# A change to a kernel

A Trainium2 kernel in raw Bass. Each change is traced through the code before it is run; then its result is given, and at the end why.

## The inputs

The reference program's inputs, by name, type and shape:

~~~text
x: float32 [50000, 64]
src: int32 [50000]
dst: int32 [50000]
edge_attr_64: float32 [50000, 64]
edge_weight: float32 [50000]
L0_gnn_W: float32 [6, 64, 64]
L0_gnn_bias: float32 [64]
L1_gnn_W1_w: float32 [64, 64]
L1_gnn_W1_b: float32 [64]
L1_gnn_W2_w: float32 [64, 64]
L1_gnn_W2_b: float32 [64]
L1_gnn_Watt_w: float32 [64, 64]
L1_gnn_Watt_b: float32 [64]
~~~

## The kernel

This version passes the check below. Parts that the changes do not touch are left out, as marked.

~~~python
from contextlib import ExitStack
import concourse.bass as bass
from concourse import mybir
from concourse.alu_op_type import AluOpType as ALU
ACT = mybir.ActivationFunctionType
AX = mybir.AxisListType
F32 = mybir.dt.float32
F16 = mybir.dt.float16
I32 = mybir.dt.int32
P = 128
D = 64
N_NODES = 50000
NT = 392
ROWS = P * NT
T = 14
NC = NT // T
PAIR = 2 * D
PAIRS = T // 2
CW = T * D
# ... lines 20 to 22 left out
ROW = 3 * D + 1
# ... lines 24 to 27 left out
ORDER = 5
HR = 4
KB = 512
# ... lines 31 to 34 left out
def steps(eng, lo, hi, step):
    with eng.Fori(0, (hi - lo) // 2) as i:
        for j in range(2):
            step(2 * i + (lo + j), (lo + j) % 2, i + (lo + j) // 2)
def one(c, step):
    step(c, c % 2, c // 2)
def build(nc, x, src, dst, dst_next, edge_w, edge_attr, W, b0, W1, b1, W2, b2, Wa, ba, out, stop=None):
    with ExitStack() as ctx:
# ... lines 43 to 46 left out
        def sem(name):
            return ctx.enter_context(nc.semaphore(name))
# ... lines 49 to 51 left out
        tables = [dram(f"segsum{k}", (TROWS, D)) for k in range(1, ORDER)]
# ... lines 53 to 58 left out
        x_pt, er_pt, out_pt = by_part(x), by_part(edge_attr), by_part(out)
        node_pt, xz_pt, htd_pt, yn_pt = by_part(node_rows), by_part(src_xz), by_part(htd_table), by_part(yn_table)
        y_pt = by_part(y_table)
        tab_pt = [by_part(t) for t in tables]
# ... lines 63 to 78 left out
        ident = sb("ident", [P, P])
# ... lines 80 to 86 left out
        zrow = sb("zrow", [P, PAIR])
        wmix = sb("wmix", [P, 6, PAIR])
        watt = sb("watt", [P, PAIR])
        w12 = sb("w12", [P, D])
# ... lines 91 to 99 left out
        gat = sb("gat", [P, 2, T, ROW])
        xbuf = sb("xbuf", [P, 2, CW])
        keep = sb("keep", [P, 2, D * T1])
        hbuf = keep[:, :, 0:CW]
        xT = sb("xT", [P, CW])
        hT = sb("hT", [P, CW])
        sq = sb("sq", [P, 2, CW])
        run = sb("run", [P, 2, D * T1])
        sout = sb("sout", [P, 2, CW])
# ... lines 109 to 111 left out
        fixp = sb("fixp", [P, ORDER + 1, PAIR])
        fixT = sb("fixT", [P, P])
        yfix = sb("yfix", [P, PAIR])
        yall = sb("yall", [P, NT * D])
        early = [NT * D]
        def early_room(n):
            early[0] -= n
            return yall[:, early[0]:early[0] + n]
# ... lines 120 to 123 left out
        wraw = early_room(6 * PAIR).rearrange("p (k d) -> p k d", k=6)
        wa_raw = early_room(PAIR)
# ... lines 126 to 129 left out
        def room(n):
            spare[0] += n
            return yall[:, spare[0] - n:spare[0]]
        xzb = room(2 * T * PAIR).rearrange("p (b t d) -> p b t d", b=2, t=T)
        erb = room(2 * CW).rearrange("p (b c) -> p b c", b=2)
        htb = room(2 * CW).rearrange("p (b c) -> p b c", b=2)
        ub = room(2 * CW).rearrange("p (b c) -> p b c", b=2)
        thb = room(2 * CW).rearrange("p (b c) -> p b c", b=2)
        ob = room(2 * CW).rearrange("p (b c) -> p b c", b=2)
        spb = room(2 * T * PAIR).rearrange("p (b t d) -> p b t d", b=2, t=T)
# ... lines 140 to 150 left out
        first_yn = room(PAIR)
        fz = room(16)
        psA = ps("psA", [P, 2 * KB])
        psB = ps("psB", [P, 2 * KB])
        psC = ps("psC", [P, 2 * KB])
        psD = ps("psD", [P, 2 * KB])
        def rows3(ap):
            return ap.rearrange("p (t d) -> p t d", d=D)
        def scanned(b, lo_=1, hi_=T1):
            return run[:, b, :].rearrange("p (d t) -> p t d", t=T1)[:, lo_:hi_, :]
        def last_scanned(b):
            return run[:, b, :].rearrange("p (d t) -> p d t", t=T1)[:, :, T]
        def expand(rows, b, out_):
# ... lines 164 to 169 stand in the diff
        s_const = sem("constants_set")
        s_load = sem("inputs_loaded")
        s_wload = sem("weights_loaded")
        s_prep = sem("prep_steps")
        s_pe0 = sem("prep_products")
# ... lines 175 to 192 left out
        s_linu = sem("linear_used")
# ... lines 194 to 198 left out
        s_relay = sem("sums_by_row_made")
        s_fsum = sem("first_segment_sums")
        s_sub = sem("older_product_subtracted")
        s_prev = [sem(f"older_product_loaded{b}") for b in range(2)]
        s_str = sem("product_transposed")
# ... lines 204 to 213 stand in the diff
        s_fixst = sem("fix_rows_stored")
# ... lines 215 to 221 stand in the diff
        s_vin = sem("fill_start_made")
        s_vins = sem("fill_start_steps")
        s_ysel = sem("segment_ends_selected")
        s_fill = sem("fill_steps")
        s_u = sem("l0_sum_made")
        s_x1 = sem("x1_made")
# ... lines 228 to 235 stand in the diff
        s_q = sem("score_terms_made")
        s_d = sem("score_steps")
# ... lines 238 to 245 stand in the diff
        s_fgot = sem("first_sums_gathered")
        s_yn = sem("update_table_ready")
        s_nl = [sem(f"node_xz_loaded{b}") for b in range(2)]
        s_sp = sem("sum_and_product_made")
        s_utr = sem("update_transposed")
# ... lines 251 to 257 stand in the diff
        block = ctx.enter_context(nc.Block())
        @block.sync
        def _(sp):
            sp.dma_start(src_i[:], src.rearrange("(p t) -> p t", t=NT)).then_inc(s_load, 16)
            sp.dma_start(dst_i[:], dst.rearrange("(p t) -> p t", t=NT)).then_inc(s_load, 16)
# ... lines 263 to 266 left out
                for h in range(2):
                    sp.dma_start(wraw[h * D:(h + 1) * D, k, h * D:(h + 1) * D], W[k]).then_inc(s_wload, 16)
            for h in range(2):
                sp.dma_start(wa_raw[h * D:(h + 1) * D, h * D:(h + 1) * D], Wa).then_inc(s_wload, 16)
            sp.dma_start(w12_raw[:, 0:D], W1).then_inc(s_wload, 16)
            sp.dma_start(w12_raw[:, D:2 * D], W2).then_inc(s_wload, 16)
            for j, b in enumerate((b0, ba, b1, b2)):
                sp.dma_start(brow[:, j, :], b.rearrange("(a d) -> a d", a=1)).then_inc(s_wload, 16)
            for t in tables:
                sp.dma_start(t[EMPTY:EMPTY + P, :], zrow[:, 0:D]).then_inc(s_zero, 16)
            sp.dma_start(y_table[EMPTY:EMPTY + P, :], zrow[:, 0:D]).then_inc(s_zero, 16)
            sp.dma_start(yn_table[EMPTY:EMPTY + P, :], zrow[:]).then_inc(s_zero, 16)
            def load_x(c, b, n):
                if not isinstance(c, int):
                    sp.wait_ge(s_xc, c - 1)
                    sp.sem_inc(s_turn)
                    sp.wait_ge(s_rowx, 3 * (c - 1))
                sp.dma_start(rows3(xbuf[:, b, :]), x_pt[:, cols(c), :]).then_inc(s_xin[b], 16)
            def store_row(c, b, n):
                sp.wait_ge(s_rowx, 3 * (c + 1))
                sp.sem_inc(s_turn)
                sp.wait_ge(s_linu, c + 2)
                sp.dma_start(node_pt[:, cols(c), :], gat[:, b]).then_inc(s_row, 16)
                sp.wait_ge(s_row, (c + 1) * 16)
                sp.sem_inc(s_rowfree)
            sp.sem_inc(s_rowfree, 2)
# ... lines 293 to 297 left out
            steps(sp, 0, NC - 2, row_step)
            one(NC - 2, store_row)
            one(NC - 1, store_row)
            sp.sem_inc(s_node)
            for k in range(1, ORDER + 1):
                g0 = (k - 1) * NC
                def load(c, b, n):
# ... lines 305 to 310 stand in the diff
                        sp.dma_start(rows3(xbuf[:, b, :]), tab_pt[k - 3][:, cols(c), :]).then_inc(s_prev[b], 16)
                def store(c, b, n):
                    if k < 3:
                        sp.wait_ge(s_relay, g0 + c + 1)
                        sp.sem_inc(s_turn)
                    elif k < ORDER:
# ... lines 317 to 337 stand in the diff
                one(NC - 2, store)
                one(NC - 1, store)
                if k < ORDER:
# ... lines 341 to 346 stand in the diff
            sp.dma_start(yn_table[FIX:FIX + P, 0:D], yfix[:, 0:D]).then_inc(s_fixst, 16)
            sp.dma_start(y_table[FIX:FIX + P, :], yfix[:, 0:D]).then_inc(s_fixst, 16)
            sp.wait_ge(s_fixst, (ORDER + 1) * 16)
            sp.wait_ge(s_yst, NC * 32)
            sp.wait_ge(s_zero, 16 * (ORDER + 1))
# ... lines 352 to 368 stand in the diff
                    sp.sem_inc(s_turn)
                sp.dma_start(xzb[:, b], xz_pt[:, cols(c), :]).then_inc(s_nl[b], 16)
            def load_edges(c, b, n):
                if not isinstance(c, int):
                    sp.wait_ge(s_linu, 2 * NC + c)
                    sp.sem_inc(s_turn)
                sp.dma_start(rows3(erb[:, b, :]), er_pt[:, cols(c), :]).then_inc(s_ld[b], 16)
                if not isinstance(c, int):
                    sp.wait_ge(s_q, c - 1)
                    sp.sem_inc(s_turn)
                sp.dma_start(rows3(htb[:, b, :]), htd_pt[:, cols(c), :]).then_inc(s_lh[b], 16)
# ... lines 380 to 393 stand in the diff
            one(0, load_edges)
            one(1, load_edges)
            steps(sp, 0, NC - 2, source_step)
            one(NC - 2, store_neighbours)
            one(NC - 1, store_neighbours)
            sp.wait_ge(s_fin, N_FIN)
            sp.dma_start(yn_table[FIX:FIX + P, D:PAIR], yfix[:, D:PAIR]).then_inc(s_fixst, 16)
            def load_nodes(c, b, n):
                if not isinstance(c, int):
                    sp.wait_ge(s_x1, 2 * NC + c - 1)
                    sp.sem_inc(s_turn)
                sp.dma_start(xzb[:, b], node_pt[:, cols(c), 0:2 * D]).then_inc(s_nl[b], 16)
# ... lines 406 to 425 stand in the diff
            g.memset(ident[:], 0.0).then_inc(s_const, 1)
            g.memset(ones[:], 1.0).then_inc(s_const, 1)
            g.memset(wraw, 0.0).then_inc(s_const, 1)
            g.memset(wa_raw, 0.0).then_inc(s_const, 1)
            g.memset(zrow[:], 0.0).then_inc(s_const, 1)
            g.memset(zeros_h, 0.0).then_inc(s_const, 1)
            g.memset(eps_c[:], EPS).then_inc(s_const, 1)
            g.iota(iota_i, [[1, NT]], base=0, channel_multiplier=0).then_inc(s_const, 1)
            g.iota(pidx_i[:], [[0, 1]], base=0, channel_multiplier=1).then_inc(s_const, 1)
            pool.wait_ge(s_const, 9)
            g.affine_select(out=ident[:], in_=ident[:], compare_op=ALU.not_equal, fill=1.0, base=0,
                            pattern=[[-1, P]], channel_multiplier=1).then_inc(s_const, 1)
            g.affine_select(out=below[:], in_=ones[:], compare_op=ALU.is_gt, fill=0.0, base=0,
                            pattern=[[1, P]], channel_multiplier=-1).then_inc(s_const, 1)
            g.affine_select(out=above[:], in_=ones[:], compare_op=ALU.is_gt, fill=0.0, base=0,
                            pattern=[[-1, P]], channel_multiplier=1).then_inc(s_const, 1)
            pool.wait_ge(s_prep, N_REP)
            def row_parts(c, b, n):
                pool.wait_ge(s_rowfree, c + 1)
                pool.wait_ge(s_xin[b], 16 * (n + 1))
                pool.sem_inc(s_started)
                g.tensor_copy(gat[:, b, :, RREP], lo[:, cols(c)]).then_inc(s_rowx, 1)
                g.tensor_copy(gat[:, b, :, RX:RX + D], rows3(xbuf[:, b, :])).then_inc(s_rowx, 1)
                pool.wait_ge(s_h, c + 1)
                pool.sem_inc(s_started)
                g.tensor_copy(gat[:, b, :, RH:RH + D], rows3(hbuf[:, b, :])).then_inc(s_rowx, 1)
            steps(pool, 0, NC, row_parts)
# ... lines 453 to 459 stand in the diff
                    pool.sem_inc(s_started)
                    for t in range(T):
                        g.indirect_dma_start(gat[:, b, t, 0:width], None, table,
                                             bass.IndirectOffsetOnAxis(ap=idx[:, b, t:t + 1], axis=0)
                                             ).then_inc(s_got[b], 16)
# ... lines 465 to 499 stand in the diff
                    pool.wait_ge(s_sp, 2 * (c - 1))
            pool.wait_ge(s_yn, 1)
            gathers((ORDER + 2) * NC, PAIR, yn_table, rep_i, freed_nodes)
        @block.scalar
        def _(act):
# ... lines 505 to 508 left out
            def node_tail(c, b, n):
# ... lines 510 to 513 left out
                a.copy(hT[:], psC[:, 0:CW]).then_inc(s_bcp, 1)
                act.wait_ge(s_lin, c + 1)
                act.wait_ge(s_rowfree, c + 1)
                a.copy(gat[:, b, :, RZ:RZ + D], rows3(psD[:, 0:CW])).then_inc(s_linu, 1)
# ... lines 518 to 521 left out
            act.sem_inc(s_linu)
            one(0, square)
            one(0, node_step)
            steps(act, 1, NC - 1, node_step)
            one(NC - 1, node_tail)
            for k in range(1, ORDER + 1):
                g0 = (k - 1) * NC
                def keep_of(c, b, n):
                    if not (k == 1 and isinstance(c, int)):
                        act.wait_ge(s_scan, 2 * (g0 + c - 1))
                    expand(same[:, bass.ds(c, 1), :].rearrange("p a t -> p (a t)"), b, keep[:, b, :]
                           ).then_inc(s_keep, 1)
# ... lines 534 to 540 stand in the diff
                def step(c, b, n):
                    copy(c, b, n)
                    keep_of(c + 2, b, n + 1)
                if k == 1:
                    act.wait_ge(s_node, 1)
                one(0, keep_of)
                one(1, keep_of)
                steps(act, 0, NC - 2, step)
                one(NC - 2, copy)
                one(NC - 1, copy)
                act.wait_ge(s_fixm, 3 * k - 1)
                a.copy(fixT[:], psC[:, P:2 * P]).then_inc(s_fixa, 1)
            if stop == "y":
                return
            def copy_x1(seq, b):
                act.wait_ge(s_ftr, seq + 1)
                a.copy(xT[:], psA[:, 0:CW]).then_inc(s_fcp, 1)
            def squares(seq, b):
                act.wait_ge(s_cen, seq + 1)
                a.activation(sq[:, b, :], psB[:, 0:CW], ACT.Square).then_inc(s_sq, 1)
            def deviations(seq, b):
                act.wait_ge(s_var, NC + seq + 1)
                a.activation(stat[:, b, 3, :], stat[:, b, 2, :], ACT.Sqrt, bias=eps_c[:], scale=1.0 / D
                             ).then_inc(s_sd, 1)
            def copy_h(seq, b):
                act.wait_ge(s_btr, NC + seq + 1)
                a.copy(hT[:], psC[:, 0:CW]).then_inc(s_bcp, 1)
            def target_tail(c, b, n):
                deviations(c, b)
# ... lines 570 to 576 stand in the diff
                deviations(c, b)
                squares(c + 1, 1 - b)
                target_out(c, b, n)
            copy_x1(0, 0)
            squares(0, 0)
            one(0, target_step)
# ... lines 583 to 590 stand in the diff
            def tanh(c, b):
                act.wait_ge(s_linu, 2 * NC + c + 2)
                a.activation(thb[:, b, :], ub[:, b, :], ACT.Tanh).then_inc(s_th, 1)
            def exponentials(c, b):
                act.wait_ge(s_d, 12 * c + 7)
                a.activation(ab[:, b], ab[:, b], ACT.Exp).then_inc(s_exp, 1)
# ... lines 597 to 607 stand in the diff
            tanh(NC - 1, 1)
            exponentials(NC - 1, 1)
            act.wait_ge(s_fin, F_MAX)
            a.activation(wts, masked, ACT.Exp, bias=fz[:, 3:4]).then_inc(s_fina, 1)
            a.activation(fz[:, 4:5], fz[:, 0:1], ACT.Exp, bias=fz[:, 3:4]).then_inc(s_fina, 1)
# ... lines 613 to 632 stand in the diff
            pe.wait_ge(s_const, N_CONST)
            pe.wait_ge(s_prep, N_IOTA)
            m.matmul(psA[:, 0:NT], zeros_h, iota_h, start=True, stop=False)
            with pe.Fori(0, NT // HR) as i:
                for j in range(HR):
                    pe.wait_ge(s_hot, 2 * HR * i + 2 * (j + 1))
                    m.matmul(psA[:, 0:NT], onehot[:, j, 0:P], onehot[:, j, P:], start=False, stop=False
                             ).then_inc(s_hot_free, 1)
            m.matmul(psA[:, 0:NT], zeros_h, iota_h, start=False, stop=True).then_inc(s_count, 1)
# ... lines 642 to 644 left out
            m.matmul(psD[:, 0:P], ones[:], diag[:], start=True, stop=True).then_inc(s_pe0, 1)
            pe.wait_ge(s_prep, N_DIAG2)
            m.matmul(psD[:, KB:KB + P], ones[:], diag[:], start=True, stop=True).then_inc(s_pe0, 1)
            pe.wait_ge(s_wload, 16 * N_WLOAD)
            m.transpose(psC[:, 0:P], wa_raw, ident[:]).then_inc(s_pe0, 1)
            m.transpose(psC[:, P:P + D], w12_raw, ident[0:D, 0:D]).then_inc(s_pe0, 1)
            pe.wait_ge(s_prep, N_PREP)
            def bias_rows(ps_, j, stop=False):
                for q in range(2):
                    n = min(KB, CW - q * KB)
                    m.matmul(ps_[:, q * KB:q * KB + n], ones[0:1, :],
                             brow[:, j, :].unsqueeze(1).to_broadcast([1, n // D, D]), start=True, stop=False)
            def linear_h(c, b, n):
                pe.wait_ge(s_h, c + 1)
                for j in range(PAIRS):
                    i_ = m.transpose(psC[:, j * P:(j + 1) * P], hbuf[:, b, j * P:(j + 1) * P], ident[:])
                i_.then_inc(s_btr, 1)
                pe.wait_ge(s_linu, c + 1)
                bias_rows(psD, 0)
                pe.wait_ge(s_bcp, c + 1)
                for j in range(PAIRS):
                    i_ = m.matmul(psD[:, j * P:(j + 1) * P], hT[:, j * P:(j + 1) * P], wmix[:, 0, :],
                                  start=False, stop=(j % 4 == 3 or j == PAIRS - 1))
                i_.then_inc(s_lin, 1)
            steps(pe, 0, NC, linear_h)
            for k in range(1, ORDER + 1):
                g0 = (k - 1) * NC
                def y_part(c, b, n):
                    if k < 3:
                        pe.wait_ge(s_relay, g0 + c + 1)
                    else:
                        pe.wait_ge(s_sub, (k - 3) * NC + c + 1)
                    for j in range(PAIRS):
                        i_ = m.transpose(psA[:, j * P:(j + 1) * P], sout[:, b, j * P:(j + 1) * P], ident[:])
                    i_.then_inc(s_str, 1)
                    pe.wait_ge(s_yadd, g0 + c + 1)
                    pe.wait_ge(s_scp, g0 + c + 1)
                    part = (psB, psD)[b]
                    for j in range(PAIRS):
                        i_ = m.matmul(part[:, j * P:(j + 1) * P], xT[:, j * P:(j + 1) * P], wmix[:, k, :],
                                      start=True, stop=True)
                    i_.then_inc(s_ymm, 1)
                steps(pe, 0, NC, y_part)
                pe.wait_ge(s_scan, 2 * k * NC)
                m.matmul(psC[:, 0:D], carry_in[:], last_scanned(1), start=True, stop=True
                         ).then_inc(s_fixm, 1)
                pe.wait_ge(s_fixv, 3 * k - 1)
                m.transpose(psC[:, P:2 * P], fixp[:, k, :], ident[:]).then_inc(s_fixm, 1)
                pe.wait_ge(s_fixa, k)
                m.matmul(psC[:, 2 * P:3 * P], fixT[:], wmix[:, k, :], start=True, stop=True
# ... lines 695 to 697 left out
            pe.wait_ge(s_fixv, 3 * ORDER)
            m.matmul(psC[:, 0:D], v_from[:], yfix[:, 0:D], start=True, stop=True).then_inc(s_vin, 1)
            def front_transpose(seq, b):
                pe.wait_ge(s_x1, seq + 1)
                for j in range(PAIRS):
                    i_ = m.transpose(psA[:, j * P:(j + 1) * P], xbuf[:, b, j * P:(j + 1) * P], ident[:])
                i_.then_inc(s_ftr, 1)
            def front_center(seq, b):
                pe.wait_ge(s_fcp, seq + 1)
                pe.wait_ge(s_h, NC + seq)
                for j in range(PAIRS):
                    i_ = m.matmul(psB[:, j * P:(j + 1) * P], xT[:, j * P:(j + 1) * P], center[:],
                                  start=True, stop=True)
                i_.then_inc(s_cen, 1)
            def attention_map(seq, b):
                pe.wait_ge(s_h, NC + seq + 1)
                for j in range(PAIRS):
                    i_ = m.transpose(psC[:, j * P:(j + 1) * P], hbuf[:, b, j * P:(j + 1) * P], ident[:])
                i_.then_inc(s_btr, 1)
                pe.wait_ge(s_linu, NC + seq + 1)
                bias_rows(psD, 1)
                pe.wait_ge(s_bcp, NC + seq + 1)
                for j in range(PAIRS):
                    i_ = m.matmul(psD[:, j * P:(j + 1) * P], hT[:, j * P:(j + 1) * P], watt[:],
                                  start=False, stop=(j % 4 == 3 or j == PAIRS - 1))
                i_.then_inc(s_lin, 1)
# ... lines 724 to 731 left out
            steps(pe, 1, NC - 1, target_step)
# ... lines 733 to 737 left out
            steps(pe, 0, NC, source_step)
            pe.wait_ge(s_fin, F_DIAG)
            m.matmul(psC[:, 0:P], ones[:], diag[:], start=True, stop=True).then_inc(s_finm, 1)
            pe.wait_ge(s_fina, 2)
            m.transpose(psC[:, P:2 * P], wts, ident[:]).then_inc(s_finm, 1)
            pe.wait_ge(s_fin, F_WTS)
# ... lines 744 to 760 stand in the diff
                front_transpose(2 * NC + c + 1, 1 - b)
                front_center(2 * NC + c + 1, 1 - b)
                update_map(c, b)
            front_transpose(2 * NC, 0)
            front_center(2 * NC, 0)
            one(0, update_step)
            steps(pe, 1, NC - 1, update_step)
            update_map(NC - 1, 1)
        @block.vector
        def _(dve):
# ... lines 771 to 773 left out
            def prep(i_, wait=True):
                i_.then_inc(s_prep, 1)
# ... lines 776 to 789 left out
            dve.sem_inc(s_hot_free, HR)
# ... lines 791 to 798 left out
            prep(v.tensor_copy(hi[:], psA[:, 0:NT]))
# ... lines 800 to 840 left out
            prep(v.tensor_scalar(diag[:], ident[:], dstf[:, 0:1], None, ALU.mult))
            assert done[0] == N_DIAG1
            dve.wait_ge(s_pe0, 2)
            prep(v.tensor_scalar(diag[:], ident[:], dstf[:, NT - 1:NT], None, ALU.mult))
            assert done[0] == N_DIAG2
            prep(v.scalar_tensor_tensor(out=carry_in[:], in0=psD[:, 0:P], scalar=dstf[:, NT - 1:NT],
                                        in1=below[:], op0=ALU.is_equal, op1=ALU.mult))
            dve.wait_ge(s_pe0, 3)
            prep(v.scalar_tensor_tensor(out=carry_to[:], in0=psD[:, KB:KB + P], scalar=dstf[:, 0:1],
# ... lines 850 to 863 left out
            prep(v.tensor_copy(watt[:], psC[:, 0:P]))
            prep(v.tensor_copy(w12[:], psC[:, P:P + D]))
            prep(v.tensor_tensor(brow[:, 2, :], brow[:, 2, :], brow[:, 3, :], ALU.add))
            prep(v.tensor_copy(center[:], ident[:]))
# ... lines 868 to 870 left out
            prep(v.memset(run[:], 0.0))
            prep(v.memset(fseg[:], 0.0))
            assert done[0] == N_PREP, done[0]
            def centered(c, b, n):
                dve.wait_ge(s_xin[b], 16 * (n + 1))
                v.tensor_reduce(stat[:, b, 0, :], rows3(xbuf[:, b, :]), AX.X, ALU.add).then_inc(s_mean, 1)
# ... lines 877 to 879 left out
                if not isinstance(c, int):
                    dve.wait_ge(s_btr, c - 1)
                    dve.wait_ge(s_rowx, 3 * (c - 1))
                v.tensor_tensor(rows3(hbuf[:, b, :]), rows3(xbuf[:, b, :]), over_d(stat[:, b, 1, :]),
                                ALU.add).then_inc(s_xc, 1)
            def inverse_deviation(seq, b):
                dve.wait_ge(s_sq, seq + 1)
                v.tensor_reduce(stat[:, b, 2, :], rows3(sq[:, b, :]), AX.X, ALU.add).then_inc(s_var, 1)
# ... lines 888 to 890 left out
            def normed(c, b, n):
                inverse_deviation(c, b)
                v.scalar_tensor_tensor(out=rows3(hbuf[:, b, :]), in0=rows3(hbuf[:, b, :]), scalar=0.0,
# ... lines 894 to 900 left out
            steps(dve, 1, NC - 1, node_step)
            one(NC - 1, normed)
            def scan_start(seq, b):
                v.tensor_copy(run[:, b, :].rearrange("p (d t) -> p d t", t=T1)[:, :, 0], last_scanned(1 - b)
                              ).then_inc(s_scan, 1)
            def scan(seq, b, keep_):
                dve.wait_ge(s_scan, 2 * seq + 1)
                v.tensor_tensor_scan(run[:, b, :], keep_, run[:, b, :], 0.0, ALU.mult, ALU.add).then_inc(s_scan, 1)
                dve.wait_ge(s_scan, 2 * seq + 2)
            fs = [0]
            def fseg_step(i_):
                i_.then_inc(s_fseg, 1)
# ... lines 913 to 924 stand in the diff
                    if k == 1:
                        at = RH
                        v.tensor_copy(hi[:, cols(c)], gat[:, b, :, RREP]).then_inc(s_vins, 1)
                    if k < 3 and not (k == 1 and isinstance(c, int)):
                        dve.wait_ge(s_relay, g0 + c - 1)
                    v.tensor_tensor(scanned(b), gat[:, b, :, at:at + D], over_d(weight[:, cols(c)]),
                                    ALU.mult).then_inc(s_gread, 1)
                    scan_start(g0 + c, b)
                    dve.wait_ge(s_gread, g0 + c + 1)
                    dve.wait_ge(s_keep, g0 + c + 1)
                    scan(g0 + c, b, keep[:, b, :])
# ... lines 936 to 942 stand in the diff
                                    ALU.mult).then_inc(s_fsum, 1)
                    dve.wait_ge(s_fsum, 3 * (g0 + c) + 1)
                    v.tensor_reduce(fpart[:], sq[:, b, :].rearrange("p (t d) -> p d t", d=D), AX.X, ALU.add).then_inc(s_fsum, 1)
                    dve.wait_ge(s_fsum, 3 * (g0 + c) + 2)
                    v.tensor_tensor(fseg[:], fseg[:], fpart[:], ALU.add).then_inc(s_fsum, 1)
                    dve.wait_ge(s_fsum, 3 * (g0 + c) + 3)
                def y_add(c, b, n):
                    dve.wait_ge(s_ymm, g0 + c + 1)
                    part = (psB, psD)[b][:, 0:CW]
                    y = yall[:, bass.ds(c * CW, CW)]
# ... lines 953 to 961 left out
                steps(dve, 1, NC - 1, step)
# ... lines 963 to 965 left out
                v.tensor_tensor(fixp[:, k, 0:D], psC[:, 0:D], fseg[:], ALU.add).then_inc(s_fixv, 1)
                if k < 3:
                    v.tensor_copy(fixp[:, k, D:PAIR], psC[:, 0:D]).then_inc(s_fixv, 1)
                else:
                    v.tensor_tensor(fixp[:, k, D:PAIR], psC[:, 0:D], fixp[:, k - 2, D:PAIR], ALU.subtract
# ... lines 971 to 978 left out
                if k == 1:
                    v.tensor_copy(yfix[:], psC[:, 2 * P:3 * P]).then_inc(s_fixv, 1)
                else:
                    v.tensor_tensor(yfix[:], psC[:, 2 * P:3 * P], yfix[:], ALU.add).then_inc(s_fixv, 1)
# ... lines 983 to 985 left out
            v.tensor_scalar(cfill[:], yfix[:, D:PAIR], ends_in[:], None, ALU.mult).then_inc(s_ysel, 1)
            dve.wait_ge(s_vin, 1)
            v.tensor_copy(vinit[:], psC[:, 0:D]).then_inc(s_vins, 1)
            dve.wait_ge(s_vins, NC + 1)
            dve.wait_ge(s_ysel, 1)
            got6 = ORDER * NC // 2
            def x1_of(seq, b, z_rows, x_rows, y_rows):
                v.tensor_tensor(rows3(xbuf[:, b, :]), y_rows, z_rows, ALU.add).then_inc(s_u, 1)
                dve.wait_ge(s_u, seq + 1)
                v.scalar_tensor_tensor(out=rows3(xbuf[:, b, :]), in0=rows3(xbuf[:, b, :]), scalar=0.0,
                                       in1=x_rows, op0=ALU.max, op1=ALU.add).then_inc(s_x1, 1)
            def h1_of(seq, b):
                inverse_deviation(NC + seq, b)
                v.scalar_tensor_tensor(out=rows3(hbuf[:, b, :]), in0=rows3(psB[:, 0:CW]), scalar=0.0,
                                       in1=over_d(stat[:, b, 0, :]), op0=ALU.max, op1=ALU.mult
                                       ).then_inc(s_h, 1)
            def fill(c, b, n):
                at = (NC - 1) - c
                filled = sout[:, b, :]
                v.tensor_tensor(rows3(filled), rows3(yall[:, bass.ds(at * CW, CW)]), over_d(last[:, cols(at)]),
                                ALU.mult).then_inc(s_ysel, 1)
                dve.wait_ge(s_ysel, c + 2)
                base = 2 * T * c
                def fill_step(s):
# ... lines 1010 to 1012 left out
                    elif isinstance(c, int) and c == 0:
                        after = vinit[:]
                    else:
                        after = sout[:, 1 - b, 0:D]
# ... lines 1017 to 1027 left out
                for s in range(1, T):
                    dve.wait_ge(s_fill, base + max(2 * (s - 1), 1))
                    fill_step(s)
                    carry_step(s - 1)
                dve.wait_ge(s_fill, base + 2 * T - 2)
                carry_step(T - 1)
                dve.wait_ge(s_fill, base + 2 * T)
                dve.wait_ge(s_got[b], 16 * T * (got6 + n + 1))
                x1_of(c, b, gat[:, b, :, RZ:RZ + D], gat[:, b, :, RX:RX + D], rows3(xbuf[:, b, :]))
# ... lines 1037 to 1041 left out
            steps(dve, 1, NC - 1, target_step)
# ... lines 1043 to 1050 left out
            got7 = (ORDER + 1) * NC // 2
            got8 = (ORDER + 2) * NC // 2
            def source_x1(c, b, n):
                dve.wait_ge(s_nl[b], 16 * (n + 1))
                dve.wait_ge(s_got[b], 16 * T * (got7 + n + 1))
                x1_of(NC + c, b, xzb[:, b, :, D:PAIR], xzb[:, b, :, 0:D], gat[:, b, :, 0:D])
            def add_attributes(c, b, n):
                dve.wait_ge(s_lin, 2 * NC + c + 1)
                dve.wait_ge(s_ld[b], 16 * (n + 1))
                v.tensor_tensor(ub[:, b, :], psD[:, 0:CW], erb[:, b, :], ALU.add).then_inc(s_linu, 1)
            def scores(c, b, n):
# ... lines 1062 to 1068 left out
                v.tensor_reduce(s1, rows3(ub[:, b, :]), AX.X, ALU.add).then_inc(s_d, 1)
# ... lines 1070 to 1075 left out
                v.tensor_tensor_scan(mx, restart[:, cols(c)], s3, m_all[:, bass.ds(c * T, 1)],
                                     ALU.add, ALU.max).then_inc(s_d, 1)
                dve.wait_ge(s_d, d0 + 4)
                v.tensor_tensor(s1, m_all[:, cols(c)], mx, ALU.subtract).then_inc(s_d, 1)
# ... lines 1080 to 1082 left out
            def sums(c, b, n):
# ... lines 1084 to 1086 left out
                scan_start(ORDER * NC + c, b)
# ... lines 1088 to 1090 left out
                v.tensor_tensor(scanned(b), rows3(hbuf[:, b, :]), over_d(ab[:, b, 1, :]),
# ... lines 1092 to 1095 left out
                dve.wait_ge(s_d, d0 + 2)
                v.tensor_scalar(s1, den, 1e-9, None, ALU.add).then_inc(s_d, 1)
                dve.wait_ge(s_d, d0 + 3)
                v.reciprocal(s1, s1).then_inc(s_d, 1)
                dve.wait_ge(s_hw, c + 1)
# ... lines 1101 to 1117 stand in the diff
            one(0, source_x1)
            one(0, source_h)
            one(0, source_step)
            steps(dve, 1, NC - 1, source_step)
            one(NC - 2, scores)
# ... lines 1123 to 1127 left out
            def fin_step(i_):
                i_.then_inc(s_fin, 1)
# ... lines 1130 to 1133 left out
            fin_step(v.tensor_scalar(diag[:], ident[:], m_all[:, NT:NT + 1], None, ALU.mult))
# ... lines 1135 to 1144 left out
            fin_step(v.tensor_tensor(wts, psC[:, 0:P], carry_to[:], ALU.mult))
# ... lines 1146 to 1151 left out
            fin_step(v.tensor_copy(wtsT, psC[:, P:2 * P]))
# ... lines 1153 to 1156 left out
            fin_step(v.tensor_tensor(d_all, psC[:, 2 * P + D:2 * P + D + 1], d_first, ALU.add))
# ... lines 1158 to 1160 left out
            fin_step(v.tensor_scalar(fseg[:], first_yn[:, D:PAIR], d_own, None, ALU.mult))
            fin_step(v.scalar_tensor_tensor(out=fseg[:], in0=fseg[:], scalar=e_first,
                                            in1=psC[:, 2 * P:2 * P + D], op0=ALU.mult, op1=ALU.add))
            fin_step(v.tensor_scalar(yfix[:, D:PAIR], fseg[:], d_all, None, ALU.mult))
            assert fin[0] == N_FIN
            def node_x1(c, b, n):
                dve.wait_ge(s_nl[b], 16 * (NC // 2 + n + 1))
                dve.wait_ge(s_got[b], 16 * T * (got8 + n + 1))
                x1_of(2 * NC + c, b, xzb[:, b, :, D:PAIR], xzb[:, b, :, 0:D], gat[:, b, :, 0:D])
            def node_h(c, b, n):
                h1_of(2 * NC + c, b)
                dve.wait_ge(s_h, 3 * NC + c + 1)
                v.tensor_tensor(spb[:, b, :, 0:D], rows3(hbuf[:, b, :]), gat[:, b, :, D:PAIR],
                                ALU.add).then_inc(s_sp, 1)
                v.tensor_tensor(spb[:, b, :, D:PAIR], rows3(hbuf[:, b, :]), gat[:, b, :, D:PAIR],
                                ALU.mult).then_inc(s_sp, 1)
            def result(c, b, n):
# ... lines 1178 to 1196 stand in the diff
def kernel(**inputs):
    import numpy as _np
    import concourse.bacc as _bacc
    from concourse import mybir as _mybir
    from concourse.bass_utils import run_bass_kernel_spmd as _run
# ... lines 1202 to 1211 left out
    after = _np.full(ROWS, N_NODES + 1, given['dst'].dtype)
# ... lines 1213 to 1224 left out
~~~

## The check

Each version is built for the chip and then run in the instruction-level simulator with its race detector on. The run must end, and the outputs must be finite and agree with the reference within bounds. A version can fail by a data race, a semaphore race, a deadlock, NaN or inf, wrong values, a read of memory that it has not written, or a refusal by the build. The simulator fills memory that was never written with NaN and refuses most reads of bytes that still belong to an earlier tile.

## Change 1, to the kernel above

~~~diff
--- before.py
+++ after.py
@@ -164,6 +164,9 @@
             return nc.scalar.copy(out_.rearrange("p (d t) -> p d t", t=T1), rows.unsqueeze(1).to_broadcast([P, D, T1]))
         def over_d(ap):
             return ap.unsqueeze(2).to_broadcast([P, T, D])
+        def stored_before(eng, sem2, c, b, n, base=0):
+            if base or not isinstance(c, int) or c >= 2:
+                eng.wait_ge(sem2[b], 16 * (base + n))
         def cols(c):
             return bass.ds(c * T, T)
         s_turn = sem("sp_turns")
@@ -204,10 +207,8 @@
         s_scp = sem("product_transpose_copied")
         s_ymm = sem("y_part_made")
         s_yadd = sem("y_part_added")
-        s_tst = sem("table_chunk_stored")
-        s_tfree = sem("table_slot_free")
-        s_xz = sem("xz_chunk_stored")
-        s_xzfree = sem("xz_slot_free")
+        s_tst = [sem(f"table_chunk_stored{b}") for b in range(2)]
+        s_xz = [sem(f"xz_chunk_stored{b}") for b in range(2)]
         s_fixm = sem("fix_products")
         s_fixv = sem("fix_steps")
         s_fixa = sem("fix_transpose_copied")
@@ -215,7 +216,7 @@
         s_pass = sem("table_ready")
         s_zero = sem("zero_rows_stored")
         s_yst = sem("y_chunk_stored")
-        s_out = sem("out_stored")
+        s_out = [sem(f"out_stored{b}") for b in range(2)]
         s_repi = sem("source_reps_ready")
         s_idx = sem("indices_staged")
         s_fseg = sem("first_sum_steps")
@@ -228,8 +229,7 @@
         s_ftr = sem("x1_transposed")
         s_fcp = sem("x1_transpose_copied")
         s_cen = sem("x1_centered")
-        s_ht = sem("target_rows_stored")
-        s_htfree = sem("target_slot_free")
+        s_ht = [sem(f"target_rows_stored{b}") for b in range(2)]
         s_ld = [sem(f"edge_rows_loaded{b}") for b in range(2)]
         s_lh = [sem(f"target_rows_loaded{b}") for b in range(2)]
         s_th = sem("tanh_made")
@@ -238,8 +238,7 @@
         s_exp = sem("exponentials_made")
         s_hw = sem("weighted_h_made")
         s_nb = sem("neighbour_sum_made")
-        s_nbst = sem("neighbour_sum_stored")
-        s_nbfree = sem("neighbour_slot_free")
+        s_nbst = [sem(f"neighbour_sum_stored{b}") for b in range(2)]
         s_fin = sem("attention_fix_steps")
         s_finm = sem("attention_fix_products")
         s_fina = sem("attention_fix_exponentials")
@@ -251,7 +250,6 @@
         s_ucp = sem("update_transpose_copied")
         s_slope = sem("leaky_slope_made")
         s_o = sem("output_made")
-        s_ofree = sem("output_slot_free")
         N_CONST, N_LOAD = 12, 4
         N_WLOAD = 2 * 6 + 2 + 2 + 4
         inv = 1.0 / NT
@@ -305,6 +303,7 @@
                     if k >= 3:
                         if not isinstance(c, int):
                             sp.wait_ge(s_sub, (k - 3) * NC + c - 1)
+                            sp.sem_inc(s_turn)
                         elif k > 3:
                             sp.wait_ge(s_sub, (k - 3) * NC - 1 + c)
                             sp.sem_inc(s_turn)
@@ -317,21 +316,16 @@
                         sp.wait_ge(s_sub, (k - 3) * NC + c + 1)
                         sp.sem_inc(s_turn)
                     if k < ORDER:
-                        sp.dma_start(tab_pt[k - 1][:, cols(c), :], rows3(sout[:, b, :])).then_inc(s_tst, 16)
+                        sp.dma_start(tab_pt[k - 1][:, cols(c), :], rows3(sout[:, b, :])).then_inc(s_tst[b], 16)
                     if k == 1:
-                        sp.dma_start(xz_pt[:, cols(c), :], gat[:, b, :, 0:2 * D]).then_inc(s_xz, 16)
-                        sp.wait_ge(s_xz, (c + 1) * 16)
-                        sp.sem_inc(s_xzfree)
-                    if k < ORDER:
-                        sp.wait_ge(s_tst, (g0 + c + 1) * 16)
-                        sp.sem_inc(s_tfree)
-                    else:
+                        sp.dma_start(xz_pt[:, cols(c), :], gat[:, b, :, 0:2 * D]).then_inc(s_xz[b], 16)
+                    if k == ORDER:
                         sp.wait_ge(s_yadd, g0 + c + 3)
                         sp.dma_start(yn_pt[:, cols(c), 0:D], rows3(yall[:, bass.ds(c * CW, CW)])).then_inc(s_yst, 16)
                         sp.dma_start(y_pt[:, cols(c), :], rows3(yall[:, bass.ds(c * CW, CW)])).then_inc(s_yst, 16)
                 def step(c, b, n):
+                    load(c + 2, b, n + 1)
                     store(c, b, n)
-                    load(c + 2, b, n + 1)
                 one(0, load)
                 one(1, load)
                 steps(sp, 0, NC - 2, step)
@@ -341,6 +335,8 @@
                     sp.wait_ge(s_fixv, 3 * k - 1)
                     sp.dma_start(tables[k - 1][FIX:FIX + P, :], fixp[:, k, 0:D]).then_inc(s_fixst, 16)
                     sp.wait_ge(s_fixst, k * 16)
+                    for b in range(2):
+                        sp.wait_ge(s_tst[b], 16 * k * (NC // 2))
                     sp.wait_ge(s_zero, 16 * (ORDER + 1))
                     sp.sem_inc(s_pass)
             sp.wait_ge(s_fixv, 3 * ORDER)
@@ -352,17 +348,16 @@
             sp.sem_inc(s_pass)
             if stop == "y":
                 for p in range(1):
-                    sp.dma_start(out.rearrange("(p t) d -> p (t d)", t=NT), yall[:]).then_inc(s_out, 16)
-                    sp.wait_ge(s_out, 16)
+                    sp.dma_start(out.rearrange("(p t) d -> p (t d)", t=NT), yall[:]).then_inc(s_out[0], 16)
+                    sp.wait_ge(s_out[0], 16)
                 return
-            sp.sem_inc(s_htfree, 2)
             def store_target(c, b, n):
                 sp.wait_ge(s_linu, NC + c + 2)
                 sp.sem_inc(s_turn)
-                sp.dma_start(htd_pt[:, cols((NC - 1) - c), :], rows3(run[:, b, 0:CW])).then_inc(s_ht, 16)
-                sp.wait_ge(s_ht, (c + 1) * 16)
-                sp.sem_inc(s_htfree)
+                sp.dma_start(htd_pt[:, cols((NC - 1) - c), :], rows3(run[:, b, 0:CW])).then_inc(s_ht[b], 16)
             steps(sp, 0, NC, store_target)
+            for b in range(2):
+                sp.wait_ge(s_ht[b], 16 * (NC // 2))
             def load_xz(c, b, n):
                 if not isinstance(c, int):
                     sp.wait_ge(s_x1, NC + c - 1)
@@ -380,14 +375,11 @@
             def store_neighbours(c, b, n):
                 sp.wait_ge(s_nb, c + 1)
                 sp.sem_inc(s_turn)
-                sp.dma_start(yn_pt[:, cols(c), D:PAIR], rows3(sout[:, b, :])).then_inc(s_nbst, 16)
-                sp.wait_ge(s_nbst, (c + 1) * 16)
-                sp.sem_inc(s_nbfree)
+                sp.dma_start(yn_pt[:, cols(c), D:PAIR], rows3(sout[:, b, :])).then_inc(s_nbst[b], 16)
             def source_step(c, b, n):
                 load_xz(c + 2, b, n + 1)
                 load_edges(c + 2, b, n + 1)
                 store_neighbours(c, b, n)
-            sp.sem_inc(s_nbfree, 2)
             sp.wait_ge(s_vins, NC + 2)
             one(0, load_xz)
             one(1, load_xz)
@@ -406,20 +398,19 @@
             def store_out(c, b, n):
                 sp.wait_ge(s_o, c + 1)
                 sp.sem_inc(s_turn)
-                sp.dma_start(out_pt[:, cols(c), :], rows3(sout[:, b, :])).then_inc(s_out, 16)
-                sp.wait_ge(s_out, (c + 1) * 16)
-                sp.sem_inc(s_ofree)
+                sp.dma_start(out_pt[:, cols(c), :], rows3(sout[:, b, :])).then_inc(s_out[b], 16)
             def update_io(c, b, n):
+                load_nodes(c + 2, b, n + 1)
                 store_out(c, b, n)
-                load_nodes(c + 2, b, n + 1)
             one(0, load_nodes)
             one(1, load_nodes)
             sp.wait_ge(s_fixst, (ORDER + 2) * 16)
             sp.sem_inc(s_yn)
-            sp.sem_inc(s_ofree, 2)
             steps(sp, 0, NC - 2, update_io)
             one(NC - 2, store_out)
             one(NC - 1, store_out)
+            for b in range(2):
+                sp.wait_ge(s_out[b], 16 * (NC // 2))
         @block.gpsimd
         def _(pool):
             g = nc.gpsimd
@@ -453,7 +444,7 @@
             pool.wait_ge(s_node, 1)
             def gathers(g0, width, table, indices, freed, at=lambda c: c):
                 def chunk(c, b, n):
-                    freed(c)
+                    freed(c, b, n)
                     pool.sem_inc(s_started)
                     g.tensor_copy(idx[:, b, :], indices[:, cols(at(c))]).then_inc(s_idx, 1)
                     pool.wait_ge(s_idx, g0 + c + 1)
@@ -465,35 +456,37 @@
                 one(0, chunk)
                 one(1, chunk)
                 steps(pool, 2, NC, chunk)
-            def freed1(c):
+            def freed1(c, b, n):
                 if not isinstance(c, int):
                     pool.wait_ge(s_gread, c - 1)
-                    pool.wait_ge(s_xzfree, c - 1)
+                    stored_before(pool, s_xz, c, b, n)
             gathers(0, ROW, node_rows, src_i, freed1)
-            pool.wait_ge(s_xzfree, NC)
+            for b in range(2):
+                pool.wait_ge(s_xz[b], 16 * (NC // 2))
             for k in range(2, ORDER + 1):
                 pool.wait_ge(s_pass, k - 1)
                 if k == 2:
                     pool.wait_ge(s_repi, 1)
-                def freed(c):
+                def freed(c, b, n):
                     pool.wait_ge(s_gread, (k - 1) * NC + c - 1)
                 gathers((k - 1) * NC, D, tables[k - 2], reps_i, freed)
             if stop == "y":
                 return
-            def freed_targets(c):
+            def freed_targets(c, b, n):
                 if isinstance(c, int):
                     pool.wait_ge(s_gread, ORDER * NC + c - 1)
                 else:
                     pool.wait_ge(s_x1, c - 1)
             gathers(ORDER * NC, ROW, node_rows, dst_i, freed_targets, at=lambda c: (NC - 1) - c)
-            def freed_sources(c):
+            def freed_sources(c, b, n):
                 pool.wait_ge(s_x1, NC + c - 1)
             pool.wait_ge(s_pass, ORDER)
             gathers((ORDER + 1) * NC, D, y_table, reps_i, freed_sources)
-            pool.wait_ge(s_nbfree, NC + 2)
+            for b in range(2):
+                pool.wait_ge(s_nbst[b], 16 * (NC // 2))
             g.indirect_dma_start(first_yn, None, yn_table[0:ROWS, :],
                                  bass.IndirectOffsetOnAxis(ap=first_row[:], axis=0)).then_inc(s_fgot, 16)
-            def freed_nodes(c):
+            def freed_nodes(c, b, n):
                 if isinstance(c, int):
                     pool.wait_ge(s_x1, 2 * NC + c - 1)
                 else:
@@ -534,7 +527,7 @@
                 def copy(c, b, n):
                     if k < 3:
                         act.wait_ge(s_scan, 2 * (g0 + c + 1))
-                        act.wait_ge(s_tfree, g0 + c + 1)
+                        stored_before(act, s_tst, c, b, n, (k - 1) * (NC // 2))
                         a.copy(rows3(sout[:, b, :]), scanned(b)).then_inc(s_relay, 1)
                     act.wait_ge(s_str, g0 + c + 1)
                     a.copy(xT[:], psA[:, 0:CW]).then_inc(s_scp, 1)
@@ -570,7 +563,7 @@
             def target_out(c, b, n):
                 copy_h(c, b)
                 act.wait_ge(s_lin, NC + c + 1)
-                act.wait_ge(s_htfree, c + 1)
+                stored_before(act, s_ht, c, b, n)
                 a.copy(run[:, b, 0:CW], psD[:, 0:CW]).then_inc(s_linu, 1)
             def target_step(c, b, n):
                 copy_x1(c + 1, 1 - b)
@@ -583,8 +576,7 @@
             steps(act, 1, NC - 1, target_step)
             deviations(NC - 1, 1)
             target_out(NC - 1, 1, 0)
-            def source_front(c, b):
-                copy_x1(NC + c, b)
+            def source_norm(c, b):
                 squares(NC + c, b)
                 deviations(NC + c, b)
                 copy_h(NC + c, b)
@@ -597,11 +589,13 @@
                 act.wait_ge(s_d, 12 * c + 8)
                 expand(decay[:, b, :], b, dx[:, b, :]).then_inc(s_keep, 1)
             def source_step(c, b, n):
+                copy_x1(NC + c + 1, 1 - b)
                 if not (isinstance(c, int) and c == 0):
                     exponentials(c - 1, 1 - b)
-                source_front(c + 1, 1 - b)
+                source_norm(c + 1, 1 - b)
                 tanh(c, b)
-            source_front(0, 0)
+            copy_x1(NC, 0)
+            source_norm(0, 0)
             one(0, source_step)
             steps(act, 1, NC - 1, source_step)
             exponentials(NC - 2, 0)
@@ -613,20 +607,20 @@
             def update_out(c, b, n):
                 for q in range(2):
                     act.wait_ge(s_utr, 2 * c + q + 1)
-                    a.copy(hT[:], psC[:, 0:CW]).then_inc(s_ucp, 1)
+                    a.copy((hT, xT)[q][:], (psC, psA)[q][:, 0:CW]).then_inc(s_ucp, 1)
                 act.wait_ge(s_lin, 3 * NC + c + 1)
                 a.mul(ob[:, b, :], psD[:, 0:CW], 0.2).then_inc(s_slope, 1)
+            def update_norm(c, b, n):
+                copy_x1(2 * NC + c, b)
+                squares(2 * NC + c, b)
+                deviations(2 * NC + c, b)
             def update_step(c, b, n):
-                copy_x1(2 * NC + c + 1, 1 - b)
-                deviations(2 * NC + c, b)
-                squares(2 * NC + c + 1, 1 - b)
+                update_norm(c + 1, 1 - b, n + b)
                 update_out(c, b, n)
-            copy_x1(2 * NC, 0)
-            squares(2 * NC, 0)
+            one(0, update_norm)
             one(0, update_step)
             steps(act, 1, NC - 1, update_step)
-            deviations(3 * NC - 1, 1)
-            update_out(NC - 1, 1, 0)
+            one(NC - 1, update_out)
         @block.tensor
         def _(pe):
             m = nc.tensor
@@ -744,17 +738,18 @@
             m.matmul(psC[:, 2 * P:2 * P + D + 1], wtsT, nd, start=True, stop=True).then_inc(s_finm, 1)
             pe.wait_ge(s_fin, N_FIN)
             def update_map(c, b):
-                pe.wait_ge(s_sp, 2 * (c + 1))
                 pe.wait_ge(s_linu, 3 * NC + c + 1)
                 bias_rows(psD, 2)
+                pe.wait_ge(s_sp, 2 * (c + 1))
                 for q in range(2):
                     for j in range(PAIRS):
-                        i_ = m.transpose(psC[:, j * P:(j + 1) * P], spb[:, b, q * PAIRS + j, :], ident[:])
+                        i_ = m.transpose((psC, psA)[q][:, j * P:(j + 1) * P], spb[:, b, q * PAIRS + j, :], ident[:])
                     i_.then_inc(s_utr, 1)
+                for q in range(2):
                     pe.wait_ge(s_ucp, 2 * c + q + 1)
                     for j in range(PAIRS):
                         t = q * PAIRS + j
-                        i_ = m.matmul(psD[:, t * D:(t + 1) * D], hT[:, j * P:(j + 1) * P], w12[:],
+                        i_ = m.matmul(psD[:, t * D:(t + 1) * D], (hT, xT)[q][:, j * P:(j + 1) * P], w12[:],
                                       start=False, stop=(t % 8 == 7 or t == T - 1))
                 i_.then_inc(s_lin, 1)
             def update_step(c, b, n):
@@ -913,12 +908,12 @@
                 fs[0] += 1
                 dve.wait_ge(s_fseg, fs[0])
             dve.sem_inc(s_yadd, 2)
-            dve.sem_inc(s_tfree, 2)
             for k in range(1, ORDER + 1):
                 g0 = (k - 1) * NC
                 weight = w1 if k < 3 else w2
                 if k == ORDER:
-                    dve.wait_ge(s_tfree, (ORDER - 1) * NC + 2)
+                    for b in range(2):
+                        dve.wait_ge(s_tst[b], 16 * (ORDER - 1) * (NC // 2))
                 def product(c, b, n):
                     dve.wait_ge(s_got[b], 16 * T * ((k - 1) * NC // 2 + n + 1))
                     at = 0
@@ -936,7 +931,7 @@
                     if k >= 3:
                         dve.wait_ge(s_prev[b], 16 * ((k - 3) * NC // 2 + n + 1))
                         if k < ORDER:
-                            dve.wait_ge(s_tfree, g0 + c + 1)
+                            stored_before(dve, s_tst, c, b, n, (k - 1) * (NC // 2))
                         v.tensor_tensor(rows3(sout[:, b, :]), scanned(b), rows3(xbuf[:, b, :]), ALU.subtract
                                         ).then_inc(s_sub, 1)
                     v.tensor_tensor(rows3(sq[:, b, :]), scanned(b), over_d(last_first[:, cols(c)]),
@@ -1101,17 +1096,16 @@
                 dve.wait_ge(s_keep, ORDER * NC + c + 1)
                 scan(ORDER * NC + c, b, dx[:, b, :])
                 dve.wait_ge(s_d, d0 + 4)
-                dve.wait_ge(s_nbfree, c + 1)
+                stored_before(dve, s_nbst, c, b, n)
                 v.tensor_tensor(rows3(sout[:, b, :]), scanned(b), over_d(s1), ALU.mult
                                 ).then_inc(s_nb, 1)
                 v.tensor_copy(sc[:, b, 2, 0:1], s1[:, 0:1]).then_inc(s_d, 1)
             def source_h(c, b, n):
                 h1_of(NC + c, b)
             def source_step(c, b, n):
+                source_x1(c + 1, 1 - b, n + b)
                 if not (isinstance(c, int) and c == 0):
                     scores(c - 1, 1 - b, n + b - 1)
-                source_x1(c + 1, 1 - b, n + b)
-                if not (isinstance(c, int) and c == 0):
                     sums(c - 1, 1 - b, n + b - 1)
                 source_h(c + 1, 1 - b, n)
                 add_attributes(c, b, n)
@@ -1178,19 +1172,19 @@
                 dve.wait_ge(s_slope, c + 1)
                 v.tensor_tensor(ob[:, b, :], psD[:, 0:CW], ob[:, b, :], ALU.max).then_inc(s_linu, 1)
                 dve.wait_ge(s_linu, 3 * NC + c + 2)
-                dve.wait_ge(s_ofree, c + 1)
+                stored_before(dve, s_out, c, b, n)
                 v.tensor_tensor(sout[:, b, :], ob[:, b, :], xbuf[:, b, :], ALU.add).then_inc(s_o, 1)
             def update_step(c, b, n):
-                if not (isinstance(c, int) and c == 0):
-                    result(c - 1, 1 - b, n)
-                node_x1(c + 1, 1 - b, n + b)
+                result(c - 2, b, n - 1)
+                node_x1(c, b, n)
                 node_h(c, b, n)
-            dve.wait_ge(s_nbfree, NC + 2)
-            one(0, node_x1)
-            one(0, update_step)
-            steps(dve, 1, NC - 1, update_step)
+            for b in range(2):
+                dve.wait_ge(s_nbst[b], 16 * (NC // 2))
+            for c in range(2):
+                one(c, node_x1)
+                one(c, node_h)
+            steps(dve, 2, NC, update_step)
             one(NC - 2, result)
-            one(NC - 1, node_h)
             one(NC - 1, result)
 _INS = ['x', 'src', 'dst', 'dst_next', 'edge_weight', 'edge_attr_64', 'L0_gnn_W', 'L0_gnn_bias', 'L1_gnn_W1_w',
         'L1_gnn_W1_b', 'L1_gnn_W2_w', 'L1_gnn_W2_b', 'L1_gnn_Watt_w', 'L1_gnn_Watt_b']
~~~

### Trace

1. Hunks in order.
 - `stored_before(eng, sem2, c, b, n, base)` is added; it waits `sem2[b] >= 16*(base+n)`.
 - `s_tst`, `s_xz`, `s_out`, `s_ht` and `s_nbst` become per-slot pairs; their `*free` semaphores go.
 - SP, products: load moves ahead of store, the waits after each store go, and each pass ends on `s_tst[b]`.
 - SP, targets, neighbours, outputs: the same, with final waits on `s_ht` and `s_out`.
 - Pool: `freed` takes `b, n`; `s_xz` and `s_nbst` guard `gat` and `yn_table`.
 - ACT: guards on `sout` and `run`; `copy_x1` is hoisted in the source phase; the update phase uses `xT` and psA for q=1.
 - PE: `update_map` uses psC/psA and hT/xT.
 - DVE: guards on `sout`; `source_x1` moves ahead of `scores`; the update loop becomes result(c-2), x1(c), h(c).

2. Constants: NT=392, T=14, NC=28, so NC//2=14 stores per slot per phase. `steps(eng, 1, 27, ...)` gives c=1 (b=1, n=0), c=2 (b=0, n=1), up to c=26 (b=0, n=13). `one` gives n=c//2. With n=c//2, slot b has had exactly n earlier stores in the phase, so `16*n` is the correct threshold, provided that n is really passed so.

3. Product tables, `s_tst`. For k=1, chunks 0 and 1 skip the wait, c=2 waits 16 and c=27 waits 208. For k=2, c=0 waits 16*14=224, all of pass 1. For k=3 and 4 DVE uses base 28 and 42. Before k=5 DVE waits 16*4*14=896, all of passes 1 to 4. Could two stores on one slot fill each other's count? Store c+2 follows a write of `sout` that waited for store c, so one store is in flight per slot. SP waits 224*k before `s_pass`, so the table is whole before a gather. This closes.

4. Load before store on SP, k>=3: load(c+2) waits `s_sub` at (k-3)*28+c+1, which is the subtraction of chunk c, after which `xbuf[b]` is free. store(c) waits for the same value. The subtraction of c does not need store(c), so SP cannot block itself. The `tab_pt[k-3]` rows read were complete at the end of pass k-2.

5. `gat` and `s_xz`: in `freed1` the looped chunk c waits 16*n on slot b, which is the xz store of c-2, and `s_gread` c-1, which is its product. After the pass both slots wait 224. The xz store of c+2 comes after that gather, so its increments cannot meet the earlier wait. Closed by `stored_before(pool, s_xz, c, b, n)`.

6. Target rows, `run[:, b, 0:CW]`. SP stores chunk c with `sp.dma_start(htd_pt[...], rows3(run[:, b, 0:CW])).then_inc(s_ht[b], 16)` after `s_linu >= NC+c+2`, and no longer waits for it inside the loop. ACT writes the slot in `target_out` after `stored_before(act, s_ht, c, b, n)`. Trips: c=2 waits `s_ht[0] >= 16`; c=25 (b=1, n=12) waits `s_ht[1] >= 192`, covering chunks 1 to 23; c=26 (n=13) waits `s_ht[0] >= 208`, covering chunks 0 to 24. The last chunk is not called by `one` but as `target_out(NC - 1, 1, 0)`, with n=0. Does the guard still hold there? c=27 is an int and at least 2, so the wait is made, but as `act.wait_ge(s_ht[1], 16 * (0 + 0))`, a wait for 0. The needed value is 208, the end of chunk 25's store.

7. Does anything else order chunk 25's store before ACT's write of `run[:, 1, 0:CW]` for chunk 27? The other waits in `target_out` are on `s_lin`, a PE count, and those in `copy_h`. Neither those nor `deviations` waits on `s_ht`. ACT's earlier wait for c=26 is on slot 0. SP's only wait that covers chunk 25 stands after `steps(sp, 0, NC, store_target)`, and SP issues store 27 only after the write in question. A DMA runs apart from its issuing queue, and the Trainium skill's DMA page gives the completion semaphore as the only ordering an author has. The old line `act.wait_ge(s_htfree, c + 1)` took its threshold from c, so the literal 0 did no harm. Now DMA 25's read of `run` slot 1 and ACT's write of the same bytes are unordered.

8. Semaphore side of the same place: store 27 can be in flight with store 25 on `s_ht[1]`. The only wait after that is 16*14=224, the full total, so no partial count is met by mixed increments.

9. Source phase. `source_x1(c+1)` writes `xbuf[1-b]`; its last reader, the PE transpose of c-1, precedes the h1 of c-1, which DVE has already finished. Of DVE's work in step c, `copy_x1(NC+c+1)` needs only that x1, so hoisting both agrees. `sums(c-1, 1-b, n+b-1)` passes (c-1)//2: c=3 gives chunk 2 with n=1, c=4 gives chunk 3 with n=1. The DVE tail calls after `one(NC - 2, scores)` are left out. `run` is reused by `scan_start` only after loads that SP issues past the `s_ht` totals.

10. Update phase. psA for q=1 is overwritten after `front_center` waited `s_fcp`; the next `front_transpose` comes after `s_ucp` 2c+2. ACT writes `xT` after `s_utr` 2c+2, behind front_center(c+1) on PE, which the Trainium skill says completes matmuls in program order. The next `copy_x1` waits for a transpose issued behind the matmuls that read `xT`. hT and psC follow the same counts. psC and psA are separate tensors.

11. Deadlock in the update phase: DVE makes x1 and h of 0 and 1; PE runs center(0), center(1), map(0); ACT runs norm(0), norm(1), out(0); then DVE does result(0), x1(2), h(2). At a middle trip h(c+1) needs center(c+1), which PE issues before map(c), and map(c) waits for result(c-1), which DVE runs before x1(c+1). No cycle. `load_nodes(c+2)` waits for x1(c), which does not depend on store(c). `result(c-2, b, n-1)` gives n=0 on the first looped trips, correct for chunks 0 and 1, and the last two go through `one`.

12. Forecast: one fault was found, and it lies in the target phase. The literal n=0 reduces the wait before chunk 27's write of `run` slot 1 to nothing, on every schedule, while chunk 25's store may still read it. A race detector that follows semaphores should report this. The earlier phases close, and the left-out lines are unlikely to add an edge from `s_ht[1]`.

Verdict before the run: it fails with a data race (chance of passing: 4 in 100).

### Result

The version failed with a data race.

~~~text
RaceCondition: Single-core race (core 0)
WRITE(run) without proper synchronization with prior op READ(run) that updates target_rows_stored1 to 208, but this WRITE only waited on target_rows_stored1 >= 192. The prior op is SDMA packets on HWDGE queue of SP (qSPDynamicHW) engines 0,1,2,3,4,5,6,7,8,9,10,11,12,13,14,15 (#397 on engine 0).
Prior Instruction I-544 :  SP DMACopy out=[dt.float32@htd_table_set:R[SP_tmp_542][[25088, 128], [1, 896]], R64[SP_bcreg1_lo:SP_bcreg1_hi]] in=[dt.float32@run_set+960:[[1920, 128], [1, 896]], R64[SP_bcreg1_lo:SP_bcreg1_hi]] queue=qSPDynamicHW mode=Copy oob_is_err=True cce_op=AluOpType.bypass single_packet=False ant_dge_precooked=True  update:S[target_rows_stored1]+=16
Current Instruction I-2970 : ACT TensorCopy wait:S[target_rows_stored1]>=0 out=[dt.float32@run_set+960:[[1920, 128], [1, 896]]] in=[dt.float32@psD_set:[[1024, 128], [1, 896]]]  update:S[linear_used]++1
~~~

## Trying a fix

Steps 6 and 7 found it: the ACT write waits `target_rows_stored1]>=0` because `target_out(NC - 1, 1, 0)` passes n=0. The 192 is chunk 25's earlier wait; 208 completes its store, the prior read of `run`. The tail call must pass n=13; no other printed call repeats this slip.

~~~diff
--- before.py
+++ after.py
@@ -576,5 +576,5 @@
             steps(act, 1, NC - 1, target_step)
             deviations(NC - 1, 1)
-            target_out(NC - 1, 1, 0)
+            one(NC - 1, target_out)
             def source_norm(c, b):
                 squares(NC + c, b)
~~~

`one` calls `target_out` with c=27, b=1, n=13, so ACT waits for 208 before overwriting slot 1. SP issues store 25 without needing chunk 27, so no cycle arises; store 27 follows that write, so its increments cannot fill the wait. The final total stays 224. A later fault may have been hidden, likeliest in the left-out DVE tail calls of `sums`, but the printed source and update phases close. Chance of passing: 88 in 100.

The patched version failed with a data race.

~~~text
RaceCondition: Single-core race (core 0)
WRITE(xbuf) without proper synchronization with prior op READ(xbuf) which is DVE instruction #3775, but this WRITE is only synchronized with DVE instructions through #3774.
Prior Instruction I-6185 : DVE TensorTensor wait:S[out_stored0]>=R[DVE_tmp_6182] out=[dt.float32@sout_set:[[1792, 128], [1, 896]]] in=[dt.float32@yall_set+10752:[[25088, 128], [1, 896]], dt.float32@xbuf_set:[[1792, 128], [1, 896]]] op=AluOpType.add  update:S[output_made]++1
Current Instruction I-6196 : DVE TensorTensor wait:S[gathered0]>=R[DVE_tmp_6193] out=[dt.float32@xbuf_set:[[1792, 128], [1, 896]]] in=[dt.float32@gat_set:[[5404, 128], [193, 14], [1, 64]], dt.float32@yall_set+64:[[25088, 128], [128, 14], [1, 64]]] op=AluOpType.add  update:S[l0_sum_made]++1
~~~

### A second try, on top of the first

The first fault is gone; a second that it hid shows, in the update phase. The prior op is the `sout` add in `result(c - 2, b, n - 1)`, which reads `xbuf` slot 0 and raises `s_o` to c-1. The write is the first add of `x1_of` in `node_x1(c, b, n)`. Formerly `update_io` stored first, so the load that x1(c) awaits followed SP's wait for `s_o` c-1. With `load_nodes` moved ahead, load c follows only `store_out(c-3)`, hence `s_o` c-2: one `result` short. Program order does not replace a semaphore between DVE instructions. DVE must wait for c-1 itself; this keeps the early load. The product loads moved likewise keep their guard, `s_sub`.

~~~diff
--- before.py
+++ after.py
@@ -1177,4 +1177,5 @@
             def update_step(c, b, n):
                 result(c - 2, b, n - 1)
+                dve.wait_ge(s_o, c - 1)
                 node_x1(c, b, n)
                 node_h(c, b, n)
~~~

At c=2 the wait is for 1, result 0's increment; at c=27 it is for 26, result 25's. Each counted increment precedes its wait on DVE and needs only a store already issued, so no cycle arises. The wait also puts the `ob` read of c-2 before result c-1, whose `s_linu` gates ACT's next write of that slot. Left-out lines of `result` could still hide a hazard, but the printed slot reuses close. Chance of passing: 88 in 100.

The patched version passed the check.

The runs confirm both cures: the `run` race left the report, and with the `s_o` wait the check passes. No run tried the second hunk alone, and the patched version was not run on a chip. No early load is given up; by the code, restoring the order in `update_io` would do too, which was not run. "the printed source and update phases close" was false: the update phase held the second race. "needs only a store already issued" is false: `result` also waits for `s_slope`. "Left-out lines of `result`" is false too: after its `def` line, the whole body stands in the diff.

## Why change 1 failed

By the DMA page of the Trainium skill, only the full completion count says that a DMA has finished. Before the change SP waited for that count after each target store and only then raised `s_htfree`, so the guard needed no round number.

The second rule is that, of its issuer's waits, a load carries to its consumer only those made before it. Moving a load ahead of a store also moves it ahead of the store's wait, and the consumer loses that order, although no wait of its own was edited, unless another wait still gives it, as `s_sub` does for the product loads. Where none does, the reuse of a buffer between two DVE instructions needs a wait or an explicit drain of its own.

For the race on `run`, a chip has the same unordered read and write, so wrong target rows are possible there; not run.

The trace in hindsight. The forecast was right in kind. Step 6 decided it, and step 7 holds that no other wait orders store 25. Step 12's "one fault was found" fell short: the update phase held a second. Step 10 leaves out the reuse of `xbuf` by DVE, and step 11 tests the moved load for deadlock alone, not for the order it had carried.

Step 4 is false in "store(c) waits for the same value", which it states for k>=3: the `s_sub` wait stands under `elif k < ORDER`, so at k=5 the store waits on `s_yadd` at g0+c+3 instead. Its conclusion that SP cannot block itself is unaffected. Step 3 is false in that chunks 0 and 1 "skip the wait" for k=1: `steps(act, 0, NC - 2, step)` passes a loop value, so `stored_before` makes the wait, for 16*0=0, to the same effect. Its "all of pass 1" for k=2, c=0 is too wide: that wait counts the stores of slot 0 alone, and c=1 waits for those of slot 1. Step 1 is false in that each pass ends on `s_tst[b]`: that wait stands under `if k < ORDER`, so the last pass has none. Its "the same" is also too wide, since of the three phases named there only the outputs move a load ahead of a store.

The first result settles the doubt that closed step 12, whether left-out lines add an edge from `s_ht[1]`: none does. The DVE tail in step 9 rested on left-out lines; the patched version passed with them as they stand.

To carry over. When a guard's threshold moves from the chunk index to a separately passed round number, check every call that passes it, above all a literal outside the loop helper; a 0 that was unused before becomes a wait for nothing. When a load moves ahead of a store, check which later accesses relied on the wait that stood before the store.
